# A change to a kernel

A Trainium2 kernel in raw Bass. Each change is traced through the code before it is run; then its result is given, and at the end why.

## The inputs

From the reference program:

~~~python
kernel_name = 'mk_vit_tower_d1_tok_img512_r4_c966cf'
~~~

The reference program's inputs, by name, type and shape:

~~~text
x: float32 [64, 3, 224, 224]
L0_tok_W: float32 [128, 2352]
L0_tok_b: float32 [128]
L0_tok_class_token: float32 [1, 128]
L0_tok_pos_embed: float32 [65, 128]
L0_attn_Wq: float32 [128, 128]
L0_attn_bq: float32 [128]
L0_attn_Wk: float32 [128, 128]
L0_attn_bk: float32 [128]
L0_attn_Wv: float32 [128, 128]
L0_attn_bv: float32 [128]
L0_attn_Wo: float32 [128, 128]
L0_attn_bo: float32 [128]
L0_ffn_ln_scale: float32 [128]
L0_ffn_ln_bias: float32 [128]
L0_ffn_shared_in_w: float32 [512, 128]
L0_ffn_shared_out_w: float32 [128, 256]
L0_ffn_shared_out_b: float32 [128]
L0_ffn_expert_in_w: float32 [512, 128]
L0_ffn_expert_out_weight: float32 [8, 128, 256]
L0_ffn_expert_out_bias: float32 [8, 128]
L0_ffn_group_gate_w: float32 [2, 128]
L0_ffn_expert_gate_w: float32 [8, 128]
L0_ffn_group_bias: float32 [2]
L0_ffn_expert_bias: float32 [8]
~~~

## The kernel

This version passes the check below. Parts that the changes do not touch are left out, as marked.

~~~python
from contextlib import ExitStack
import numpy as np
import concourse.bass as bass
from concourse import mybir
F32 = mybir.dt.float32
F32R = mybir.dt.float32r
ALU = mybir.AluOpType
ACT = mybir.ActivationFunctionType
AX = mybir.AxisListType
IMAGES, CHANNELS, SIDE, GRID = 64, 3, 224, 8
PATCH = SIDE // GRID
NPATCH = GRID * GRID
SEQ = NPATCH + 1
D = 128
IN_D = CHANNELS * PATCH * PATCH
NMAIN = IN_D // 128
NTAIL = IN_D - NMAIN * 128
GROUP_IMAGES = 8
GROUPS = IMAGES // GROUP_IMAGES
TOK = GROUP_IMAGES * NPATCH
TILES = TOK // 128
HEADS, DH = 8, 16
HP = HEADS // 2
H = 256
HC = H // 128
EXPERTS, EG = 8, 4
NGATE = 2 + EXPERTS
# ... lines 28 to 31 left out
C_ID, C_PAR, C_TRI, C_THR, C_HROW, C_HMASK, C_PMASK = 0, 128, 130, 146, 150, 158, 286
C_B2, C_HEAD = 302, 304
NCONST = 312
V_POS, V_TOK_B, V_BK, V_BV, V_SCALE, V_BIAS = NCONST, NCONST + 64, NCONST + 65, NCONST + 66, NCONST + 67, NCONST + 68
NCOLS = NCONST + 69
# ... lines 37 to 52 left out
        self.sem = ctx.enter_context(nc.semaphore(name))
        self.per = per
def need(engine, event, g, k=None):
    value = event.per * g + (event.per if k is None else k)
    if isinstance(value, int) and value <= 0:
        return
    engine.wait_ge(event.sem, value)
def vit_tower(nc, A, out):
    ctx = ExitStack()
    with ctx:
# ... lines 63 to 68 left out
        const = sb("const", [128, NCOLS])
# ... lines 70 to 74 left out
        w_gate = sb("w_gate", [128, NGATE])
# ... lines 76 to 81 left out
        wq, wk, wv, wo = (w_attn[:, i, :] for i in range(4))
        ident = const[:, C_ID:C_ID + 128]
        pos_t = const[:, V_POS:V_POS + NPATCH]
        tok_b, bk_col, bv_col, ln_scale, ln_bias = (const[:, v:v + 1] for v in (V_TOK_B, V_BK, V_BV, V_SCALE, V_BIAS))
        x_main = sb("x_main", [128, NMAIN, TOK])
# ... lines 87 to 103 left out
        v_bd = sb("v_bd", [128, IMAGES // 2, HP, 2, 32])
# ... lines 105 to 117 left out
        h2 = [sb(f"h2_{i}", [128, TOK]) for i in range(2)]
# ... lines 119 to 122 left out
        z_nat = sb("z_nat", [128, TOK])
        z_t = sb("z_t", [128, TOK])
        z_hi = sb("z_hi", [128, TOK], F32R)
        z_lo = sb("z_lo", [128, TOK], F32R)
        cls_scores = sb("cls_scores", [128, IMAGES // 2 * HEADS])
# ... lines 128 to 137 left out
        count = sb("count", [128, TILES, EXPERTS + 1])
# ... lines 139 to 142 left out
        count_t = sb("count_t", [EXPERTS + 1, TOK])
        silu = [sb(f"silu{i}", [128, TOK]) for i in range(2)]
# ... lines 145 to 149 left out
        y_out = sb("y_out", [128, TOK])
# ... lines 151 to 166 left out
        cc_col = sb("cc_col", [128, 1])
        v_cls_rows = sb("v_cls_rows", [128, D])
        h_cls_bo = sb("h_cls_bo", [128, D])
        tc_max0 = sb("tc_max0", [128, 4])
        tc_max = sb("tc_max", [128, 4])
        tc_shift = x_main[:, 8, 0:4 * NPATCH].rearrange("p (a m) -> p a m", m=NPATCH)
        tc_exp = x_main[:, 9, 0:4 * NPATCH].rearrange("p (a m) -> p a m", m=NPATCH)
        tc_cc = sb("tc_cc", [128, 4])
        tc_cc_exp = sb("tc_cc_exp", [128, 4])
        tc_sum = sb("tc_sum", [128, 3, 4])
        tc_prob = x_main[:, 10, 0:4 * NPATCH].rearrange("p (a m) -> p a m", m=NPATCH)
        tc_pcc = sb("tc_pcc", [128, 4])
# ... lines 179 to 184 stand in the diff
        B0 = ps("B0", [128, 512])
        B1 = ps("B1", [128, 512])
        O = ps("O", [128, 512])
        C0 = ps("C0", [128, 512])
# ... lines 189 to 193 left out
        stored = ev("stored", 32)
        acc_full, hT_done = ev("acc_full"), ev("hT_done")
# ... lines 196 to 201 left out
        ks_step, cscore_done, qn_done = ev("ks_step", 2), ev("cscore_done"), ev("qn_done")
# ... lines 203 to 207 left out
        pt_full, pt_done, pv_full = ev("pt_full", TILES), ev("pt_done", TILES), ev("pv_full", TILES)
        pcls_done, acls_done = ev("pcls_done", 2), ev("acls_done", 4)
        o1_done, attn_done = ev("o1_done", 4), ev("attn_done", 8)
        ot_full, ot_done, y_full = ev("ot_full"), ev("ot_done"), ev("y_full")
        hbo_done, h2_done = ev("hbo_done"), ev("h2_done")
        bn2_done, mv2_step = ev("bn2_done", TILES), ev("mv2_step", 6)
        var2_done, rstd2_done = ev("var2_done"), ev("rstd2_done")
        z_done, zt_full, zt_done = ev("z_done", TILES), ev("zt_full"), ev("zt_done", 2)
        zlo_done = ev("zlo_done")
        hhi_done, hlo_done = ev("hhi_done", HC), ev("hlo_done", HC)
        whi_done, wlo_done = ev("whi_done", 0), ev("wlo_done", 0)
        g_full, shift_done, rexp_done = ev("g_full"), ev("shift_done"), ev("rexp_done")
        route_step, comb_done, count_done = ev("route_step", 17), ev("comb_done"), ev("count_done")
        cnt_full, cnt_done = ev("cnt_full"), ev("cnt_done")
        ina_full, inb_full = ev("ina_full", 4), ev("inb_full", 4)
        silu_done, hid_done = ev("silu_done", 4), ev("hid_done", 4)
        sh_full, ysh_done = ev("sh_full"), ev("ysh_done")
        e_full, prod_done = ev("e_full", 2 * TILES), ev("prod_done", 2 * TILES)
# ... lines 226 to 230 left out
        tpe, tact, tdve, tpool = ev("tpe", 0), ev("tact", 0), ev("tdve", 0), ev("tpool", 0)
# ... lines 232 to 251 left out
        def has_last(g):
            return not (isinstance(g, int) and g == 0)
        def out_rows(g, b2):
            rows = out.rearrange("(g t b) n d -> g b n t d", t=TILES, b=2)
# ... lines 256 to 263 stand in the diff
        @block.sync
        def _(sp):
            def load_x(g):
                for i, (a, b) in enumerate(PIECES):
                    need(sp, x_used, g - 1, i + 1)
                    src = A["x_main"][bass.ds(g, 1), :, a:b, :].rearrange("g p j t -> (g p) j t")
                    sp.dma_start(x_main[:, a:b, :], src).then_inc(x_in[i].sem, 16)
                need(sp, acc_full, g - 1)
                src = A["x_tail"][bass.ds(g, 1), :, :].rearrange("g p t -> (g p) t")
                sp.dma_start(x_tail[:, :], src).then_inc(x_in[-1].sem, 16)
            def store(g):
                need(sp, yout_done, g)
                for b2 in range(2):
                    sp.dma_start(out_rows(g, b2), y_out[64 * b2:64 * b2 + 64, :].rearrange("n (t d) -> n t d", d=D))\
                        .then_inc(stored.sem, 16)
            load_x(0)
            load_x(1)
            for dst, src in ffn_loads:
                sp.dma_start(dst, src).then_inc(w_ffn.sem, 16)
            load_x(2)
            load_x(3)
            with sp.Fori(4, GROUPS) as g:
                store(g - 4)
                load_x(g)
# ... lines 288 to 294 stand in the diff
            mm = nc.tensor.matmul
            def transposes(dst, tiles, rows=128):
                for t, src in enumerate(tiles):
                    last = nc.tensor.transpose(dst[0:rows, t * 128:(t + 1) * 128], src, ident)
# ... lines 299 to 370 left out
            def prob_v(g, p):
# ... lines 372 to 377 left out
                for hp in range(HP):
                    c = (p % 2) * 256 + hp * 64
                    pair = v_bd[:, bass.ds(g * TILES + p, 1), hp, :, :].rearrange("p a b c -> p (a b c)")
# ... lines 381 to 398 left out
            def z_transpose(g):
                need(pe, z_done, g)
                if has_next(g):
                    need(pe, hnt_done, g + 1)
# ... lines 403 to 421 stand in the diff
                    need(pe, hid_done, g, k - 1)
                need(pe, zlo_done, g)
                for bank, first, full in ((a_bank, c * 128, ina_full), (b_bank, H + c * 128, inb_full)):
                    cols = slice(first, first + 128)
                    mm(bank[:, 0:n], w_in_hi[:, net, cols], z_hi[:, 0:n], start=True, stop=False)
                    mm(bank[:, 0:n], w_in_hi[:, net, cols], z_lo[:, 0:n], start=False, stop=False)
                    mm(bank[:, 0:n], w_in_lo[:, net, cols], z_hi[:, 0:n], start=False, stop=True)\
# ... lines 429 to 440 stand in the diff
                if t == 0:
# ... lines 442 to 448 stand in the diff
                if final:
                    last.then_inc(sh_full.sem, 1)
            def expert(g, u, rows):
                t, half = u // 2, u % 2
                if u == 0:
                    need(pe, hlo_done, g)
                elif u == 1 and not (isinstance(g, int) and g >= GROUPS - 1):
                    need(pe, sub_done, g + 1)
                elif u == 3:
                    need(pe, ysh_done, g)
                elif u >= 4:
                    need(pe, prod_done, g, u - 3)
                if isinstance(g, int) and g == GROUPS:
                    need(pe, prod_done, g - 1)
                dst = expert_bank(u)
                cols = slice(t * 128, t * 128 + rows)
                for c in range(HC):
                    w_hi, w_lo = (w[:, c, half * EG:(half + 1) * EG, :].rearrange("p e d -> p (e d)")
                                  for w in (w_eout_hi, w_eout_lo))
                    h_hi, h_lo = hidden_hi[:, c, cols], hidden_lo[:, c, cols]
                    mm(dst[0:rows, :], h_hi, w_hi, start=(c == 0), stop=False)
# ... lines 470 to 475 stand in the diff
            pe.wait_ge(hcls_step.sem, 4)
            nc.tensor.transpose(B1[:, 0:128], hn_cls[:, :], ident).then_inc(cpe.sem, 1)
# ... lines 478 to 487 left out
            nc.tensor.transpose(C0[:, 128:256], qn_cls[:, :], ident).then_inc(cpe.sem, 1)
# ... lines 489 to 492 left out
            def body(g, par):
                nxt, last = has_next(g), has_last(g)
# ... lines 495 to 504 left out
                if last:
                    if isinstance(g, int) and g == 1:
# ... lines 507 to 512 stand in the diff
                    ffn_in(g - 1, 3, TOK)
                fill(0, 1)
# ... lines 515 to 521 left out
                score(g, 2)
                fill(6, 9)
# ... lines 524 to 529 stand in the diff
                if last:
                    counts(g - 1, TILES, 128)
# ... lines 532 to 540 left out
                if last:
                    shared_out(g - 1, 2, 128, False)
                    shared_out(g - 1, 3, 128, True)
                    expert(g - 1, 0, 128)
                attn_transpose(g)
                if nxt:
                    to_natural(g + 1)
# ... lines 548 to 553 stand in the diff
                    expert(g - 1, 3, 128)
                if nxt:
                    normed_t(g + 1)
# ... lines 557 to 562 stand in the diff
                    expert(g - 1, 7, 128)
            pe.wait_ge(cdve.sem, 19)
# ... lines 565 to 608 stand in the diff
        @block.scalar
        def _(act):
            def go(dst, src, func=ACT.Copy, **kw):
                return nc.scalar.activation(dst, src, func, **kw)
            def natural(g, par):
                need(act, nat_full, g)
                need(act, h2_done, g - 2)
                go(h_nat[par][:, :], B0[:, :]).then_inc(nat_done.sem, 1)
            def normed_t(g):
                need(act, hnt_full, g)
                go(hn_t[:, :], B1[:, :]).then_inc(hnt_done.sem, 1)
            def k_plain(g):
                need(act, k_full, g)
                go(k_t[:, :], B1[:, :], ACT.Relu, bias=bk_col[:, 0:1]).then_inc(kt_done.sem, 1)
# ... lines 623 to 649 left out
            def probs_out(g, p):
# ... lines 651 to 653 left out
                go(probs_t[p % 2][:, :], prob_bank(p)[:, :]).then_inc(pt_done.sem, 1)
            def attn_out(g):
                need(act, ot_full, g)
                go(attn_t[:, :], B1[:, :]).then_inc(ot_done.sem, 1)
            def z_out(g, n):
                need(act, zt_full, g)
                need(act, inb_full, g - 1)
                for dst in (z_hi, z_t):
                    go(dst[:, 0:n], B1[:, 0:n], ACT.Identity, scale=ln_scale[:, 0:1], bias=ln_bias[:, 0:1])\
# ... lines 663 to 668 stand in the diff
                go(e_exp[0:rows, 0:2 * tiles, :], e_shift[0:rows, 0:2 * tiles, :], ACT.Exp).then_inc(rexp_done.sem, 1)
            def silus(g, k, n):
                need(act, ina_full, g, k + 1)
                if k >= 2:
# ... lines 673 to 682 stand in the diff
                    for dst, src in first_loads:
                        act.dma_start(dst, src).then_inc(w_first.sem, 16)
                elif i == 2:
                    for dst, src in row_loads:
                        act.dma_start(dst, src).then_inc(w_row.sem, 16)
            act.wait_ge(cpe.sem, 1)
            go(hn_cls_t[:, :], B1[:, 0:128]).then_inc(cact.sem, 1)
            act.wait_ge(cpe.sem, 3)
            go(k_cls_t[:, :], C0[:, 0:1]).then_inc(cact.sem, 1)
            go(qn_cls_t[:, :], C0[:, 128:129]).then_inc(cact.sem, 1)
# ... lines 693 to 700 left out
            def body(g, par):
                nxt, last = has_next(g), has_last(g)
# ... lines 703 to 711 left out
                    silus(g - 1, 3, TOK)
                exps(g, 0)
# ... lines 714 to 719 stand in the diff
                    route_exp(g - 1, TILES, 128)
                else:
                    act.wait_ge(w_ffn.sem, FFN)
                    for i in range(2):
                        go(w_in_hi[:, i], w_in_raw[i][:, :]).then_inc(whi_done.sem, 1)
# ... lines 725 to 730 stand in the diff
                probs_out(g, 3)
                attn_out(g)
# ... lines 733 to 738 stand in the diff
                        go(w_eout_hi[:, c].rearrange("p e d -> p (e d)"), w_eout_raw[c].rearrange("p a b -> p (a b)"))\
# ... lines 740 to 759 stand in the diff
            hidden_high(GROUPS, 0, IMAGES)
            hidden_high(GROUPS, 1, IMAGES)
            counts_out(GROUPS, IMAGES)
        @block.vector
        def _(dve):
            v = nc.vector
            def bcast(ap, n):
                return ap.unsqueeze(len(ap.shape)).to_broadcast(list(ap.shape) + [n])
            def moments(src, stats, m, var, scale, offset, bn_done, step, var_done, g, tiles, rows):
                r, T = slice(0, rows), slice(0, tiles)
                for t in range(tiles):
                    v.bn_stats(stats[r, t, :], src[r, t * 128:(t + 1) * 128]).then_inc(bn_done.sem, 1)
                need(dve, bn_done, g, tiles)
                v.tensor_tensor(m[r, 1, T], stats[r, T, 1], stats[r, T, 4], ALU.add).then_inc(step.sem, 1)
                v.tensor_tensor(m[r, 2, T], stats[r, T, 1], stats[r, T, 4], ALU.subtract).then_inc(step.sem, 1)
# ... lines 775 to 851 left out
            def attn_sum(g, half):
# ... lines 853 to 857 left out
                dst = attn_nat[:, 2 * half:2 * half + 2].rearrange("p a h e d -> p (a h) e d")
# ... lines 859 to 863 left out
            def residual(g, par):
                need(dve, y_full, g)
                need(dve, hbo_done, g)
                v.tensor_tensor(h2[par][:, :], B0[:, :], h_nat[par][:, :], ALU.add).then_inc(h2_done.sem, 1)
            def norm2(g, src, tiles, rows):
                need(dve, h2_done, g)
                moments(src, stats2, mv2, var2, 1.0 + LN_EPS, LN_EPS * LN_EPS, bn2_done, mv2_step, var2_done, g, tiles,
                        rows)
                need(dve, rstd2_done, g)
# ... lines 873 to 879 stand in the diff
                v.tensor_tensor(e_logit[r, 0:S].rearrange("p (t a) e -> p t (a e)", a=2), gates_ps[:, :, 2:NGATE],
                                gb[:, :, 2:NGATE], ALU.add).then_inc(route_step.sem, 1)
            def choose(g, tiles, rows):
                def chained(ins):
                    nonlocal n
                    ins.then_inc(route_step.sem, 1)
                    n += 1
                    need(dve, route_step, g, n)
                n = 2
                r, T, S = slice(0, rows), tiles, 2 * tiles
                need(dve, route_step, g, n)
                chained(v.tensor_tensor(g_sel[r, 0:T, 1], g_logit[r, 0:T, 1], g_logit[r, 0:T, 0], ALU.is_gt))
                chained(v.tensor_scalar(g_sel[r, 0:T, 0], g_sel[r, 0:T, 1], -1.0, 1.0, ALU.mult, ALU.add))
                chained(v.tensor_reduce(e_max[r, 0:S], e_logit[r, 0:S], AX.X, ALU.max))
                need(dve, rexp_done, g - 1)
                v.tensor_tensor(e_shift[r, 0:S], e_logit[r, 0:S], bcast(e_max[r, 0:S], EG), ALU.subtract)\
                    .then_inc(shift_done.sem, 1)
                lj = e_logit[r, 0:S].unsqueeze(2).to_broadcast([rows, S, EG, EG])
                ge = e_ge[r, 0:S].rearrange("p s (i j) -> p s i j", j=EG)
                chained(v.tensor_tensor(ge, lj, bcast(e_logit[r, 0:S], EG), ALU.is_ge))
                chained(v.tensor_tensor(e_ge[r, 0:S], e_ge[r, 0:S],
                                        const[r, C_TRI:C_TRI + 16].unsqueeze(1).to_broadcast([rows, S, 16]), ALU.mult))
                chained(v.tensor_reduce(e_row[r, 0:S], ge, AX.X, ALU.add))
                chained(v.tensor_reduce(e_col[r, 0:S], ge.rearrange("p s i j -> p s j i"), AX.X, ALU.add))
                chained(v.tensor_tensor(e_top[r, 0:S], e_row[r, 0:S], e_col[r, 0:S], ALU.subtract))
                chained(v.tensor_tensor(e_row[r, 0:S], e_top[r, 0:S],
                                        const[r, C_THR:C_THR + EG].unsqueeze(1).to_broadcast([rows, S, EG]), ALU.is_lt))
                cnt = count[r, 0:T, 0:EXPERTS].rearrange("p t (a e) -> p t a e", e=EG)
                need(dve, cnt_full, g - 1)
                v.tensor_tensor(cnt, e_row[r, 0:S].rearrange("p (t a) e -> p t a e", a=2), bcast(g_sel[r, 0:T], EG),
                                ALU.mult).then_inc(count_done.sem, 1)
            def weights(g, tiles, rows):
# ... lines 912 to 917 left out
                r, T, S = slice(0, rows), tiles, 2 * tiles
# ... lines 919 to 932 left out
                assert n == route_step.per, n
            def hidden_mul(g, k, n):
                net, c = k // 2, k % 2
# ... lines 936 to 948 stand in the diff
                if u == 0:
                    need(dve, comb_done, g)
                if half == 0:
                    if t >= 2:
                        need(dve, tree_done, g, t - 1)
                    else:
                        need(dve, tree_done, g - 1, t + 3)
                src = expert_bank(u)
                v.tensor_tensor(prod[t % 2][0:rows, half, :].rearrange("p (e d) -> p e d", d=D),
                                src[0:rows, :].rearrange("p (e d) -> p e d", d=D),
                                bcast(comb[0:rows, t, half * EG:(half + 1) * EG], D), ALU.mult).then_inc(prod_done.sem, 1)
# ... lines 960 to 966 stand in the diff
            v.tensor_tensor(h_cls[:, :], cls_row[:, :], pos0_row[:, :], ALU.mult).then_inc(hcls_step.sem, 1)
            v.tensor_copy(k_sel[:, 0:HEADS], const[:, C_HEAD:C_HEAD + HEADS]).then_inc(cdve.sem, 1)
# ... lines 969 to 977 left out
            v.tensor_tensor(q_cls_raw[:, :], O[:, 0:128], bq_row[:, :], ALU.add).then_inc(cdve.sem, 1)
            v.tensor_tensor(k_cls_raw[:, :], O[:, 128:256], bk_row[:, :], ALU.add).then_inc(cdve.sem, 1)
# ... lines 980 to 1000 left out
            v.tensor_tensor(cc_mul[:, :], qn_cls[:, :], k_cls[:, :], ALU.mult).then_inc(cdve.sem, 1)
            v.tensor_tensor(v_cls_rows[:, :], v_cls[:, :], const[:, C_HMASK:C_HMASK + 128], ALU.mult)\
                .then_inc(cdve.sem, 1)
            v.tensor_tensor(h_cls_bo[:, :], h_cls[:, :], bo2[:, :], ALU.add).then_inc(cdve.sem, 1)
# ... lines 1005 to 1008 left out
            v.tensor_tensor(cc_pick[:, :], cc_row[:, :], const[:, C_HROW:C_HROW + 8], ALU.mult).then_inc(cdve.sem, 1)
            dve.wait_ge(cdve.sem, 18)
            dve.wait_ge(cact.sem, 3)
            v.tensor_scalar(k_sel[:, HEADS:16], const[:, C_HEAD:C_HEAD + HEADS], qn_cls_t[:, 0:1], None, ALU.mult)\
                .then_inc(cdve.sem, 1)
# ... lines 1014 to 1019 stand in the diff
                    logits(g - 1, TILES, 128)
                q_add(g)
                q_norm(g)
                if last and has_last(g - 1):
                    output(g - 2, TILES, 128)
                if last:
                    hidden_mul(g - 1, 0, TOK)
# ... lines 1027 to 1032 stand in the diff
                if last:
# ... lines 1034 to 1039 stand in the diff
                    weights(g - 1, TILES, 128)
# ... lines 1041 to 1050 stand in the diff
                if nxt:
                    norm1(g + 1, 1 - par)
# ... lines 1053 to 1057 left out
                norm2(g, h2[par], TILES, 128)
                if last:
                    for u in range(3, 2 * TILES):
# ... lines 1061 to 1124 stand in the diff
        @block.gpsimd
        def _(pool):
# ... lines 1127 to 1130 left out
            def norm_scale2(g, tiles, rows):
                need(pool, var2_done, g)
                q.tensor_tensor(rstd2[0:rows, 0:tiles], var2[0:rows, 0:tiles], neg_half[0:rows, 0:tiles], ALU.pow)\
                    .then_inc(rstd2_done.sem, 1)
            def bias_residual(g, par):
                need(pool, nat_done, g)
                need(pool, hn_done, g)
                q.tensor_tensor(h_nat[par][:, :].rearrange("p (t d) -> p t d", d=D),
                                h_nat[par][:, :].rearrange("p (t d) -> p t d", d=D),
                                bo2[:, :].unsqueeze(1).to_broadcast([128, TILES, D]), ALU.add).then_inc(hbo_done.sem, 1)
            def class_value(g, half):
                need(pool, rec_done, g, half + 1)
                need(pool, attn_done, g - 1, 4 * half + 4)
                pair = slice(2 * half, 2 * half + 2)
                q.tensor_tensor(p_cls[half][:, :, :, :], exp_cls[:, pair],
                                row_rec[:, pair], ALU.mult).then_inc(pcls_done.sem, 1)
                need(pool, pcls_done, g, half + 1)
                for a in range(2):
                    q.tensor_tensor(attn_cls[half][:, a],
# ... lines 1150 to 1155 stand in the diff
                    q.tensor_tensor(w_in_lo[:, i], w_in_raw[i][:, :], w_in_hi[:, i].bitcast(F32), ALU.subtract)\
                        .then_inc(wlo_done.sem, 1)
# ... lines 1158 to 1163 left out
            def z_low(g, n):
                need(pool, zt_done, g)
                need(pool, inb_full, g - 1)
                q.tensor_tensor(z_lo[:, 0:n], z_t[:, 0:n], z_hi[:, 0:n].bitcast(F32), ALU.subtract)\
                    .then_inc(zlo_done.sem, 1)
# ... lines 1169 to 1172 left out
            def expert_sum(g, t, rows):
                need(pool, prod_done, g, 2 * t + 2)
                r, p = slice(0, rows), prod[t % 2]
                q.tensor_tensor(p[r, 0, :], p[r, 0, :], p[r, 1, :], ALU.add).then_inc(tree1_done.sem, 1)
                need(pool, tree1_done, g, t + 1)
                q.tensor_tensor(p[r, 0, 0:2 * D], p[r, 0, 0:2 * D], p[r, 0, 2 * D:4 * D], ALU.add)\
                    .then_inc(tree2_done.sem, 1)
                need(pool, tree2_done, g, t + 1)
                if t == 0:
                    need(pool, yout_done, g - 1)
                q.tensor_tensor(routed[r, t, :], p[r, 0, 0:D], p[r, 0, D:2 * D], ALU.add)\
                    .then_inc(tree_done.sem, 1)
# ... lines 1185 to 1190 left out
            q.tensor_scalar(cls_var[:, :], cls_mv[:, 1:2], LN_EPS, None, ALU.add).then_inc(cpow_step.sem, 1)
# ... lines 1192 to 1195 left out
            def body(g, par):
                nxt, last = has_next(g), has_last(g)
# ... lines 1198 to 1200 left out
                if last:
                    hidden_low(g - 1, 0, TOK)
# ... lines 1203 to 1208 stand in the diff
                    expert_sum(g - 1, 0, 128)
                norm_scale2(g, TILES, 128)
                if last:
                    for t in range(1, TILES):
                        expert_sum(g - 1, t, 128)
                else:
                    weights_low()
# ... lines 1216 to 1237 stand in the diff
           L0_attn_bk, L0_attn_Wv, L0_attn_bv, L0_attn_Wo, L0_attn_bo, L0_ffn_ln_scale, L0_ffn_ln_bias,
           L0_ffn_shared_in_w, L0_ffn_shared_out_w, L0_ffn_shared_out_b, L0_ffn_expert_in_w,
# ... lines 1240 to 1274 left out
    for name, a in layouts.items():
        a = np.ascontiguousarray(a)
        arrays[f"in_{name}"] = a
        A[name] = nc.dram_tensor(f"in_{name}", a.shape, mybir.dt.from_np(a.dtype), kind="ExternalInput").ap()
# ... lines 1279 to 1282 left out
~~~

## The check

Each version is built for the chip and then run in the instruction-level simulator with its race detector on. The run must end, and the outputs must be finite and agree with the reference within bounds. A version can fail by a data race, a semaphore race, a deadlock, NaN or inf, wrong values, a read of memory that it has not written, or a refusal by the build. The simulator fills memory that was never written with NaN and refuses most reads of bytes that still belong to an earlier tile. The race detector takes semaphore waits and drains, with what follows from them, as order. Queue order serves between TensorE's matmuls and transposes, except in the row-tile case below; on another engine it does not order a compute instruction's write after an earlier compute instruction's read, whatever the distance. It also counts as data races, when nothing orders them, two engines on one PSUM bank and 32-partition quadrant, reads included; two matmuls from different row tiles of one tiling mode into one bank and quadrant; and two Pool instructions in which different Q7 cores both read or both write the same 16 partitions, the cores being counted from each operand's start partition. A wait on an engine's compute instruction covers its earlier compute instructions. Most reads of SBUF or PSUM bytes last written under another tensor's name are refused, padding included.

## Change 1, to the kernel above

~~~diff
--- before.py
+++ after.py
@@ -179,6 +179,7 @@
         tc_pcc_bd = sb("tc_pcc_bd", [128, 2, 16, 2])
         tc_prob_t = sb("tc_prob_t", [128, 256])
         tc_pv = x_main[:, 0:IMAGES // 2 * D // TOK, :].rearrange("p j (a d) -> p (j a) d", d=D)
+        y_cls = x_main[:, 12, 0:D]
         tc_attn_t = sb("tc_attn_t", [128, IMAGES])
         acc = ps("acc", [128, 512])
         scores = ps("scores", [128, 2, 512])
@@ -256,8 +257,18 @@
             return rows[bass.ds(g, 1), b2, 1:SEQ, :, :].rearrange("g n t d -> (g n) t d")
         def prob_bank(p):
             return (B0, B1, B0, B0)[p]
-        def ffn_banks(k):
+        def is_class(g):
+            return isinstance(g, int) and g == GROUPS
+        def ffn_banks(g, k):
+            if is_class(g):
+                return O[:, 128 * k:128 * k + 64], O[:, 128 * k + 64:128 * k + 128]
             return (C0, C1) if k % 2 == 0 else (scores[:, 0, :], scores[:, 1, :])
+        def gate_bank(g):
+            return B0 if is_class(g) else C0
+        def count_bank(g):
+            return B0[:, 128:256] if is_class(g) else B1
+        def shared_bank(g):
+            return B0[:, 256:384] if is_class(g) else C0
         def expert_bank(u):
             return (C1, scores[:, 0, :], scores[:, 1, :], C0)[u % 4]
         block = ctx.enter_context(nc.Block())
@@ -288,7 +299,7 @@
             for g in range(GROUPS - 4, GROUPS):
                 store(g)
             need(sp, yout_done, GROUPS)
-            sp.dma_start(out[:, 0, :], y_out[0:IMAGES, 0:D]).then_inc(stored.sem, 16)
+            sp.dma_start(out[:, 0, :], y_cls[0:IMAGES, 0:D]).then_inc(stored.sem, 16)
             sp.wait_ge(stored.sem, 32 * GROUPS + 16)
         @block.tensor
         def _(pe):
@@ -403,19 +414,20 @@
                 transposes(B1, [z_nat[:, t * 128:(t + 1) * 128] for t in range(TILES)]).then_inc(zt_full.sem, 1)
             def gates(g, tiles, rows):
                 need(pe, zt_done, g)
-                need(pe, prod_done, g - 1)
+                if not is_class(g):
+                    need(pe, prod_done, g - 1)
                 for t in range(tiles):
-                    last = mm(C0[0:rows, t * NGATE:(t + 1) * NGATE], z_t[:, t * 128:t * 128 + rows], w_gate[:, :],
+                    last = mm(gate_bank(g)[0:rows, t * NGATE:(t + 1) * NGATE], z_t[:, t * 128:t * 128 + rows], w_gate[:, :],
                               start=True, stop=True)
                 last.then_inc(g_full.sem, 1)
             def ffn_in(g, k, n):
                 net, c = k // 2, k % 2
-                a_bank, b_bank = ffn_banks(k)
-                if k == 0:
+                a_bank, b_bank = ffn_banks(g, k)
+                if is_class(g):
+                    pass
+                elif k == 0:
                     need(pe, route_step, g, 2)
                     need(pe, prod_done, g - 1)
-                elif k == 1 and isinstance(g, int) and g == GROUPS:
-                    need(pe, hid_done, g - 1)
                 elif k == 1:
                     need(pe, sub_done, g)
                 else:
@@ -429,12 +441,12 @@
                         .then_inc(full.sem, 1)
             def counts(g, tiles, rows):
                 need(pe, count_done, g)
-                if isinstance(g, int) and g >= GROUPS - 1:
-                    need(pe, zt_done, g)
-                else:
+                if isinstance(g, int) and g == GROUPS - 1:
+                    need(pe, zt_done, g + 1)
+                elif not is_class(g):
                     need(pe, pt_done, g + 1, 2)
                 for t in range(tiles):
-                    last = nc.tensor.transpose(B1[0:EXPERTS + 1, t * 128:t * 128 + rows], count[0:rows, t, :],
+                    last = nc.tensor.transpose(count_bank(g)[0:EXPERTS + 1, t * 128:t * 128 + rows], count[0:rows, t, :],
                                                ident[0:rows, 0:rows])
                 last.then_inc(cnt_full.sem, 1)
             def shared_out(g, t, rows, final):
@@ -442,7 +454,7 @@
                     need(pe, hid_done, g)
                     need(pe, cnt_done, g)
                 cols = slice(t * 128, t * 128 + rows)
-                dst = C0[0:rows, t * D:(t + 1) * D]
+                dst = shared_bank(g)[0:rows, t * D:(t + 1) * D]
                 for c in range(HC):
                     mm(dst, hidden[:, c, cols], w_sout[:, c, :], start=(c == 0), stop=False)
                 last = mm(dst, count_t[:, cols], out_bias[:, :], start=False, stop=True)
@@ -470,6 +482,32 @@
                     mm(dst[0:rows, :], h_hi, w_lo, start=False, stop=False)
                     last = mm(dst[0:rows, :], h_lo, w_hi, start=False, stop=(c == HC - 1))
                 last.then_inc(e_full.sem, 1)
+            def class_scores():
+                need(pe, cscore_done, GROUPS - 1)
+                need(pe, hT_done, GROUPS - 1)
+                for half in range(2):
+                    last = nc.tensor.transpose(acc[:, half * 128:(half + 1) * 128],
+                                               cls_scores[:, half * 128:(half + 1) * 128], ident)
+                last.then_inc(tpe.sem, 1)
+            def class_probs():
+                pe.wait_ge(tdve.sem, 11)
+                for half in range(2):
+                    last = nc.tensor.transpose(acc[:, 256 + half * 128:256 + (half + 1) * 128],
+                                               tc_prob[:, 2 * half:2 * half + 2, :].rearrange("p b m -> p (b m)"), ident)
+                last.then_inc(tpe.sem, 1)
+            def class_values():
+                pe.wait_ge(tact.sem, 3)
+                pe.wait_ge(tdve.sem, 13)
+                pe.wait_ge(tpool.sem, 1)
+                mm(acc[:, 0:IMAGES], v_cls_rows[:, :], tc_pcc_bd[:, :, :, :].rearrange("p a b c -> p (a b c)"),
+                   start=True, stop=False, skip_group_check=True)
+                for pair in range(IMAGES // 2):
+                    last = mm(acc[:, 2 * pair:2 * pair + 2], tc_pv[:, pair, :], const[:, C_B2:C_B2 + 2],
+                              start=False, stop=(pair == IMAGES // 2 - 1), skip_group_check=True)
+                last.then_inc(tpe.sem, 1)
+            def class_out():
+                pe.wait_ge(tact.sem, 4)
+                mm(acc[0:IMAGES, 128:256], tc_attn_t[:, :], wo[:, :], start=True, stop=True).then_inc(tpe.sem, 1)
             patch(0, 0, 12)
             pe.wait_ge(w_first.sem, FIRST)
             pe.wait_ge(w_row.sem, ROW)
@@ -507,6 +545,8 @@
                         pe.wait_ge(wlo_done.sem, 4)
                     ffn_in(g - 1, 0, TOK)
                     ffn_in(g - 1, 1, TOK)
+                if not nxt:
+                    class_scores()
                 q_transpose(g)
                 if last:
                     ffn_in(g - 1, 2, TOK)
@@ -524,6 +564,8 @@
                 prob_transpose(g, 1)
                 fill(9, 10)
                 prob_v(g, 1)
+                if not nxt:
+                    class_probs()
                 score(g, 3)
                 fill(10, 13)
                 prob_transpose(g, 2)
@@ -548,6 +590,8 @@
                 if last:
                     expert(g - 1, 1, 128)
                 out_proj(g)
+                if not nxt:
+                    class_values()
                 if last:
                     expert(g - 1, 2, 128)
                 if last:
@@ -557,6 +601,8 @@
                 if last:
                     expert(g - 1, 4, 128)
                     expert(g - 1, 5, 128)
+                if not nxt:
+                    class_out()
                 z_transpose(g)
                 if last:
                     expert(g - 1, 6, 128)
@@ -565,44 +611,26 @@
             groups(pe, body)
             L = GROUPS - 1
             gates(L, TILES, 128)
-            need(pe, cscore_done, L)
-            for half in range(2):
-                last = nc.tensor.transpose(O[:, half * 128:(half + 1) * 128],
-                                           cls_scores[:, half * 128:(half + 1) * 128], ident)
-            last.then_inc(tpe.sem, 1)
-            ffn_in(L, 0, TOK)
-            ffn_in(L, 1, TOK)
-            ffn_in(L, 2, TOK)
-            ffn_in(L, 3, TOK)
-            pe.wait_ge(tdve.sem, 11)
-            for half in range(2):
-                last = nc.tensor.transpose(B0[:, half * 128:(half + 1) * 128],
-                                           tc_prob[:, 2 * half:2 * half + 2, :].rearrange("p b m -> p (b m)"), ident)
-            last.then_inc(tpe.sem, 1)
+            for k in range(4):
+                ffn_in(L, k, TOK)
+            need(pe, z_done, GROUPS, 1)
+            nc.tensor.transpose(B1[:, 0:IMAGES], z_nat[0:IMAGES, 0:128], ident[0:IMAGES, 0:IMAGES])\
+                .then_inc(zt_full.sem, 1)
             counts(L, TILES, 128)
             for t in range(TILES):
                 shared_out(L, t, 128, t == TILES - 1)
-            for u in range(6):
+            gates(GROUPS, 1, IMAGES)
+            for u in range(4):
                 expert(L, u, 128)
-            pe.wait_ge(tdve.sem, 14)
-            pe.wait_ge(tpool.sem, 1)
-            mm(O[:, 0:IMAGES], v_cls_rows[:, :], tc_pcc_bd[:, :, :, :].rearrange("p a b c -> p (a b c)"),
-               start=True, stop=False, skip_group_check=True)
-            for pair in range(IMAGES // 2):
-                last = mm(O[:, 2 * pair:2 * pair + 2], tc_pv[:, pair, :], const[:, C_B2:C_B2 + 2],
-                          start=False, stop=(pair == IMAGES // 2 - 1), skip_group_check=True)
-            last.then_inc(tpe.sem, 1)
+            ffn_in(GROUPS, 0, IMAGES)
+            ffn_in(GROUPS, 1, IMAGES)
+            expert(L, 4, 128)
+            ffn_in(GROUPS, 2, IMAGES)
+            ffn_in(GROUPS, 3, IMAGES)
+            expert(L, 5, 128)
+            counts(GROUPS, 1, IMAGES)
             expert(L, 6, 128)
-            pe.wait_ge(tact.sem, 4)
-            mm(B0[0:IMAGES, 0:D], tc_attn_t[:, :], wo[:, :], start=True, stop=True).then_inc(tpe.sem, 1)
             expert(L, 7, 128)
-            need(pe, z_done, GROUPS, 1)
-            nc.tensor.transpose(B1[:, 0:IMAGES], z_nat[0:IMAGES, 0:128], ident[0:IMAGES, 0:IMAGES])\
-                .then_inc(zt_full.sem, 1)
-            gates(GROUPS, 1, IMAGES)
-            for k in range(4):
-                ffn_in(GROUPS, k, IMAGES)
-            counts(GROUPS, 1, IMAGES)
             shared_out(GROUPS, 0, IMAGES, True)
             expert(GROUPS, 0, IMAGES)
             expert(GROUPS, 1, IMAGES)
@@ -663,6 +691,8 @@
                         .then_inc(zt_done.sem, 1)
             def hidden_high(g, c, n):
                 need(act, hid_done, g, HC + c + 1)
+                if is_class(g):
+                    need(act, e_full, g - 1, 2)
                 go(hidden_hi[:, c, 0:n], silu[c][:, 0:n]).then_inc(hhi_done.sem, 1)
             def route_exp(g, tiles, rows):
                 need(act, shift_done, g)
@@ -673,10 +703,10 @@
                     need(act, hid_done, g, k - 1)
                 else:
                     need(act, hlo_done, g - 1, k + 1)
-                go(silu[k % 2][:, 0:n], ffn_banks(k)[0][:, 0:n], ACT.Silu).then_inc(silu_done.sem, 1)
+                go(silu[k % 2][:, 0:n], ffn_banks(g, k)[0][:, 0:n], ACT.Silu).then_inc(silu_done.sem, 1)
             def counts_out(g, n):
                 need(act, cnt_full, g)
-                go(count_t[:, 0:n], B1[0:EXPERTS + 1, 0:n]).then_inc(cnt_done.sem, 1)
+                go(count_t[:, 0:n], count_bank(g)[0:EXPERTS + 1, 0:n]).then_inc(cnt_done.sem, 1)
             for i, (a, b) in enumerate(PIECES):
                 act.dma_start(w_patch[:, a:b, :], A["w_patch"][:, a:b, :]).then_inc(w_piece[i].sem, 16)
                 if i == 1:
@@ -714,6 +744,10 @@
                 if last:
                     hidden_high(g - 1, 0, TOK)
                 exps(g, 1)
+                if not nxt:
+                    act.wait_ge(tdve.sem, 4)
+                    go(tc_exp[:, :, :], tc_shift[:, :, :], ACT.Exp).then_inc(tact.sem, 1)
+                    go(tc_cc_exp[:, :], tc_cc[:, :], ACT.Exp).then_inc(tact.sem, 1)
                 probs_out(g, 0)
                 if last:
                     hidden_high(g - 1, 1, TOK)
@@ -725,6 +759,9 @@
                 exps(g, 2)
                 probs_out(g, 1)
                 exps(g, 3)
+                if not nxt:
+                    act.wait_ge(tpe.sem, 2)
+                    go(tc_prob_t[:, :], acc[:, 256:512]).then_inc(tact.sem, 1)
                 probs_out(g, 2)
                 if last:
                     counts_out(g - 1, TOK)
@@ -733,6 +770,9 @@
                 if nxt:
                     natural(g + 1, 1 - par)
                     normed_t(g + 1)
+                else:
+                    act.wait_ge(tpe.sem, 3)
+                    go(tc_attn_t[:, :], acc[:, 0:IMAGES]).then_inc(tact.sem, 1)
                 z_out(g, TOK)
                 if not last:
                     for c in range(HC):
@@ -740,20 +780,13 @@
                             .then_inc(whi_done.sem, 1)
             groups(act, body)
             L = GROUPS - 1
-            route_exp(L, TILES, 128)
-            act.wait_ge(tdve.sem, 4)
-            go(tc_exp[:, :, :], tc_shift[:, :, :], ACT.Exp).then_inc(tact.sem, 1)
-            go(tc_cc_exp[:, :], tc_cc[:, :], ACT.Exp).then_inc(tact.sem, 1)
             for k in range(4):
                 silus(L, k, TOK)
-            act.wait_ge(tpe.sem, 2)
-            go(tc_prob_t[:, :], B0[:, 0:256]).then_inc(tact.sem, 1)
+            z_out(GROUPS, IMAGES)
             hidden_high(L, 0, TOK)
             hidden_high(L, 1, TOK)
+            route_exp(L, TILES, 128)
             counts_out(L, TOK)
-            act.wait_ge(tpe.sem, 3)
-            go(tc_attn_t[:, :], O[:, 0:IMAGES]).then_inc(tact.sem, 1)
-            z_out(GROUPS, IMAGES)
             route_exp(GROUPS, 1, IMAGES)
             for k in range(4):
                 silus(GROUPS, k, IMAGES)
@@ -873,7 +906,7 @@
                 normalise(z_nat, src, mv2, rstd2, z_done, tiles, rows)
             def logits(g, tiles, rows):
                 r, T, S = slice(0, rows), tiles, 2 * tiles
-                gates_ps = C0[r, 0:T * NGATE].rearrange("p (t n) -> p t n", n=NGATE)
+                gates_ps = gate_bank(g)[r, 0:T * NGATE].rearrange("p (t n) -> p t n", n=NGATE)
                 gb = gate_b[r, :].unsqueeze(1).to_broadcast([rows, T, NGATE])
                 need(dve, g_full, g)
                 v.tensor_tensor(g_logit[r, 0:T], gates_ps[:, :, 0:2], gb[:, :, 0:2], ALU.add).then_inc(route_step.sem, 1)
@@ -936,13 +969,15 @@
                 need(dve, silu_done, g, k + 1)
                 need(dve, inb_full, g, k + 1)
                 dst = silu[c] if net else hidden[:, c]
-                v.tensor_tensor(dst[:, 0:n], silu[k % 2][:, 0:n], ffn_banks(k)[1][:, 0:n], ALU.mult)\
+                v.tensor_tensor(dst[:, 0:n], silu[k % 2][:, 0:n], ffn_banks(g, k)[1][:, 0:n], ALU.mult)\
                     .then_inc(hid_done.sem, 1)
             def shared_add(g, src, tiles, rows):
                 need(dve, sh_full, g)
-                need(dve, stored, g - 1)
-                v.tensor_tensor(y_out[0:rows, 0:tiles * D], C0[0:rows, 0:tiles * D], src[0:rows, 0:tiles * D], ALU.add)\
-                    .then_inc(ysh_done.sem, 1)
+                if not is_class(g):
+                    need(dve, stored, g - 1)
+                dst = y_cls if is_class(g) else y_out
+                v.tensor_tensor(dst[0:rows, 0:tiles * D], shared_bank(g)[0:rows, 0:tiles * D],
+                                src[0:rows, 0:tiles * D], ALU.add).then_inc(ysh_done.sem, 1)
             def weigh(g, u, rows):
                 t, half = u // 2, u % 2
                 need(dve, e_full, g, u + 1)
@@ -960,7 +995,8 @@
             def output(g, tiles, rows):
                 need(dve, ysh_done, g)
                 need(dve, tree_done, g, tiles)
-                v.tensor_tensor(y_out[0:rows, 0:tiles * D], y_out[0:rows, 0:tiles * D],
+                y = y_cls if is_class(g) else y_out
+                v.tensor_tensor(y[0:rows, 0:tiles * D], y[0:rows, 0:tiles * D],
                                 routed[0:rows, 0:tiles].rearrange("p t d -> p (t d)"), ALU.add).then_inc(yout_done.sem, 1)
             dve.wait_ge(w_first.sem, FIRST)
             dve.wait_ge(w_row.sem, ROW)
@@ -1014,6 +1050,40 @@
             v.tensor_reduce(cc_col[:, :], cc_pick[:, :], AX.X, ALU.add).then_inc(cdve.sem, 1)
             tokens(0)
             norm1(0, 0)
+            def class_max():
+                dve.wait_ge(tpe.sem, 1)
+                s = acc[:, 0:256].rearrange("p (a m) -> p a m", m=NPATCH)
+                v.tensor_reduce(tc_max0[:, :], s, AX.X, ALU.max).then_inc(tdve.sem, 1)
+                dve.wait_ge(tdve.sem, 1)
+                v.tensor_scalar(tc_max[:, :], tc_max0[:, :], cc_col[:, 0:1], None, ALU.max).then_inc(tdve.sem, 1)
+                dve.wait_ge(tdve.sem, 2)
+                v.tensor_tensor(tc_shift[:, :, :], s, bcast(tc_max[:, :], NPATCH), ALU.subtract)\
+                    .then_inc(tdve.sem, 1)
+                v.tensor_scalar(tc_cc[:, :], tc_max[:, :], -1.0, cc_col[:, 0:1], ALU.mult, ALU.add)\
+                    .then_inc(tdve.sem, 1)
+            def class_softmax():
+                dve.wait_ge(tact.sem, 2)
+                v.tensor_reduce(tc_sum[:, 0, :], tc_exp[:, :, :], AX.X, ALU.add).then_inc(tdve.sem, 1)
+                dve.wait_ge(tdve.sem, 5)
+                v.tensor_tensor(tc_sum[:, 1, :], tc_sum[:, 0, :], tc_cc_exp[:, :], ALU.add).then_inc(tdve.sem, 1)
+                dve.wait_ge(tdve.sem, 6)
+                v.reciprocal(tc_sum[:, 2, :], tc_sum[:, 1, :]).then_inc(tdve.sem, 1)
+                dve.wait_ge(tdve.sem, 7)
+                v.tensor_tensor(tc_pcc[:, :], tc_cc_exp[:, :], tc_sum[:, 2, :], ALU.mult).then_inc(tdve.sem, 1)
+                dve.wait_ge(tdve.sem, 8)
+                for half in range(2):
+                    v.tensor_tensor(tc_pcc_bd[:, half],
+                                    tc_pcc[:, 2 * half:2 * half + 2].unsqueeze(1).to_broadcast([128, 16, 2]),
+                                    bcast(const[:, C_PMASK:C_PMASK + 16], 2), ALU.mult).then_inc(tdve.sem, 1)
+                v.tensor_tensor(tc_prob[:, :, :], tc_exp[:, :, :], bcast(tc_sum[:, 2, :], NPATCH), ALU.mult)\
+                    .then_inc(tdve.sem, 1)
+            def class_weigh(half):
+                dve.wait_ge(tact.sem, 3)
+                pairs = slice(16 * half, 16 * half + 16)
+                v.tensor_tensor(tc_pv[0:64, pairs, :].rearrange("p a (h e d) -> p (a h) e d", e=2, d=DH),
+                                v_bd[0:64, pairs, :, 0, :].rearrange("p a h (e d) -> p (a h) e d", e=2),
+                                bcast(tc_prob_t[0:64, 128 * half:128 * half + 128]
+                                      .rearrange("p (a e) -> p a e", e=2), DH), ALU.mult).then_inc(tdve.sem, 1)
             def body(g, par):
                 nxt, last = has_next(g), has_last(g)
                 if last:
@@ -1027,6 +1097,8 @@
                     hidden_mul(g - 1, 1, TOK)
                     hidden_mul(g - 1, 2, TOK)
                     hidden_mul(g - 1, 3, TOK)
+                if not nxt:
+                    class_max()
                 row_maxes(g, 0)
                 row_maxes(g, 1)
                 row_sums(g, 0)
@@ -1034,6 +1106,8 @@
                     choose(g - 1, TILES, 128)
                 row_maxes(g, 2)
                 row_sums(g, 1)
+                if not nxt:
+                    class_softmax()
                 attn_scale(g, 0)
                 row_maxes(g, 3)
                 if last:
@@ -1041,10 +1115,14 @@
                 row_sums(g, 2)
                 attn_sum(g, 0)
                 row_sums(g, 3)
+                if not nxt:
+                    class_weigh(0)
                 attn_scale(g, 1)
                 attn_sum(g, 1)
                 if nxt:
                     tokens(g + 1)
+                else:
+                    class_weigh(1)
                 if last:
                     shared_add(g - 1, h2[1 - par], TILES, 128)
                     weigh(g - 1, 0, 128)
@@ -1061,64 +1139,34 @@
                         weigh(g - 1, u, 128)
             groups(dve, body)
             L = GROUPS - 1
+            logits(L, TILES, 128)
+            dve.wait_ge(tpe.sem, 4)
+            v.tensor_tensor(h2[0][0:IMAGES, 0:D], acc[0:IMAGES, 128:256], h_cls_bo[0:IMAGES, :], ALU.add)\
+                .then_inc(h2_done.sem, 1)
+            norm2(GROUPS, h2[0], 1, IMAGES)
+            for k in range(4):
+                hidden_mul(L, k, TOK)
+            choose(L, TILES, 128)
             output(L - 1, TILES, 128)
-            logits(L, TILES, 128)
-            choose(L, TILES, 128)
             weights(L, TILES, 128)
-            dve.wait_ge(tpe.sem, 1)
-            s = O[:, 0:256].rearrange("p (a m) -> p a m", m=NPATCH)
-            v.tensor_reduce(tc_max0[:, :], s, AX.X, ALU.max).then_inc(tdve.sem, 1)
-            dve.wait_ge(tdve.sem, 1)
-            v.tensor_scalar(tc_max[:, :], tc_max0[:, :], cc_col[:, 0:1], None, ALU.max).then_inc(tdve.sem, 1)
-            dve.wait_ge(tdve.sem, 2)
-            v.tensor_tensor(tc_shift[:, :, :], s, bcast(tc_max[:, :], NPATCH), ALU.subtract).then_inc(tdve.sem, 1)
-            v.tensor_scalar(tc_cc[:, :], tc_max[:, :], -1.0, cc_col[:, 0:1], ALU.mult, ALU.add).then_inc(tdve.sem, 1)
-            hidden_mul(L, 0, TOK)
-            dve.wait_ge(tact.sem, 2)
-            v.tensor_reduce(tc_sum[:, 0, :], tc_exp[:, :, :], AX.X, ALU.add).then_inc(tdve.sem, 1)
-            dve.wait_ge(tdve.sem, 5)
-            v.tensor_tensor(tc_sum[:, 1, :], tc_sum[:, 0, :], tc_cc_exp[:, :], ALU.add).then_inc(tdve.sem, 1)
-            dve.wait_ge(tdve.sem, 6)
-            v.reciprocal(tc_sum[:, 2, :], tc_sum[:, 1, :]).then_inc(tdve.sem, 1)
-            dve.wait_ge(tdve.sem, 7)
-            v.tensor_tensor(tc_pcc[:, :], tc_cc_exp[:, :], tc_sum[:, 2, :], ALU.mult).then_inc(tdve.sem, 1)
-            dve.wait_ge(tdve.sem, 8)
-            for half in range(2):
-                v.tensor_tensor(tc_pcc_bd[:, half],
-                                tc_pcc[:, 2 * half:2 * half + 2].unsqueeze(1).to_broadcast([128, 16, 2]),
-                                bcast(const[:, C_PMASK:C_PMASK + 16], 2), ALU.mult).then_inc(tdve.sem, 1)
-            v.tensor_tensor(tc_prob[:, :, :], tc_exp[:, :, :], bcast(tc_sum[:, 2, :], NPATCH), ALU.mult)\
-                .then_inc(tdve.sem, 1)
-            hidden_mul(L, 1, TOK)
-            hidden_mul(L, 2, TOK)
-            hidden_mul(L, 3, TOK)
-            dve.wait_ge(tact.sem, 3)
-            v.tensor_tensor(tc_pv[0:64, :, :].rearrange("p a (h d) -> p (a h) d", d=DH)[:, 0:128].rearrange("p (a e) d -> p a e d", e=2),
-                            v_bd[0:64, 0:16, :, 0, :].rearrange("p a h (e d) -> p (a h) e d", e=2),
-                            bcast(tc_prob_t[0:64, 0:128].rearrange("p (a e) -> p a e", e=2), DH), ALU.mult)\
-                .then_inc(tdve.sem, 1)
             shared_add(L, h2[1], TILES, 128)
             weigh(L, 0, 128)
             weigh(L, 1, 128)
-            v.tensor_tensor(tc_pv[0:64, :, :].rearrange("p a (h d) -> p (a h) d", d=DH)[:, 128:256].rearrange("p (a e) d -> p a e d", e=2),
-                            v_bd[0:64, 16:32, :, 0, :].rearrange("p a h (e d) -> p (a h) e d", e=2),
-                            bcast(tc_prob_t[0:64, 128:256].rearrange("p (a e) -> p a e", e=2), DH), ALU.mult)\
-                .then_inc(tdve.sem, 1)
-            v.tensor_copy(tc_sum[:, 0, :], tc_sum[:, 2, :]).then_inc(tdve.sem, 1)
-            for u in range(2, 7):
-                weigh(L, u, 128)
-            dve.wait_ge(tpe.sem, 4)
-            v.tensor_tensor(h2[0][0:IMAGES, 0:D], B0[0:IMAGES, 0:D], h_cls_bo[0:IMAGES, :], ALU.add)\
-                .then_inc(h2_done.sem, 1)
-            norm2(GROUPS, h2[0], 1, IMAGES)
-            weigh(L, 7, 128)
-            output(L, TILES, 128)
             logits(GROUPS, 1, IMAGES)
             choose(GROUPS, 1, IMAGES)
+            weigh(L, 2, 128)
+            weigh(L, 3, 128)
             weights(GROUPS, 1, IMAGES)
-            for k in range(4):
-                hidden_mul(GROUPS, k, IMAGES)
+            hidden_mul(GROUPS, 0, IMAGES)
+            hidden_mul(GROUPS, 1, IMAGES)
+            weigh(L, 4, 128)
+            hidden_mul(GROUPS, 2, IMAGES)
+            hidden_mul(GROUPS, 3, IMAGES)
+            weigh(L, 5, 128)
+            weigh(L, 6, 128)
+            weigh(L, 7, 128)
             shared_add(GROUPS, h2[0], 1, IMAGES)
+            output(L, TILES, 128)
             weigh(GROUPS, 0, IMAGES)
             weigh(GROUPS, 1, IMAGES)
             output(GROUPS, 1, IMAGES)
@@ -1150,6 +1198,14 @@
                                     p_cls[half][:, a].unsqueeze(3).to_broadcast([128, HP, 2, DH]),
                                     v_cls_hp[:, :, :].unsqueeze(2).to_broadcast([128, HP, 2, DH]), ALU.mult)\
                         .then_inc(acls_done.sem, 1)
+            def class_weigh():
+                need(pool, acls_done, GROUPS - 1)
+                pool.wait_ge(tact.sem, 3)
+                q.tensor_tensor(tc_pv[64:128, :, :].rearrange("p a (h e d) -> p (a h) e d", e=2, d=DH),
+                                v_bd[64:128, :, :, 1, :].rearrange("p a h (e d) -> p (a h) e d", e=2),
+                                tc_prob_t[64:128, :].rearrange("p (a e) -> p a e", e=2).unsqueeze(3)
+                                .to_broadcast([64, 128, 2, DH]), ALU.mult).then_inc(tpool.sem, 1)
+                pool.wait_ge(tpool.sem, 1)
             def weights_low():
                 for i in range(2):
                     pool.wait_ge(whi_done.sem, i + 1)
@@ -1203,6 +1259,8 @@
                     hidden_low(g - 1, 1, TOK)
                 class_value(g, 0)
                 class_value(g, 1)
+                if not nxt:
+                    class_weigh()
                 if nxt:
                     norm_scale1(g + 1)
                 if last:
@@ -1216,22 +1274,16 @@
             groups(pool, body)
             L = GROUPS - 1
             z_low(L, TOK)
-            pool.wait_ge(tact.sem, 3)
-            q.tensor_tensor(tc_pv[64:128, :, :].rearrange("p a (h e d) -> p (a h) e d", e=2, d=DH),
-                            v_bd[64:128, :, :, 1, :].rearrange("p a h (e d) -> p (a h) e d", e=2),
-                            tc_prob_t[64:128, :].rearrange("p (a e) -> p a e", e=2).unsqueeze(3)
-                            .to_broadcast([64, 128, 2, DH]), ALU.mult).then_inc(tpool.sem, 1)
-            pool.wait_ge(tpool.sem, 1)
+            norm_scale2(GROUPS, 1, IMAGES)
             hidden_low(L, 0, TOK)
             hidden_low(L, 1, TOK)
+            z_low(GROUPS, IMAGES)
             expert_sum(L, 0, 128)
             expert_sum(L, 1, 128)
-            expert_sum(L, 2, 128)
-            norm_scale2(GROUPS, 1, IMAGES)
-            expert_sum(L, 3, 128)
-            z_low(GROUPS, IMAGES)
             hidden_low(GROUPS, 0, IMAGES)
             hidden_low(GROUPS, 1, IMAGES)
+            expert_sum(L, 2, 128)
+            expert_sum(L, 3, 128)
             expert_sum(GROUPS, 0, IMAGES)
 OUT_SHAPE = (IMAGES, SEQ, D)
 def kernel(x, L0_tok_W, L0_tok_b, L0_tok_class_token, L0_tok_pos_embed, L0_attn_Wq, L0_attn_bq, L0_attn_Wk,
~~~

### Trace

**Step 1, the diff in order.**
- `y_cls` becomes a view of `x_main` row 12.
- Helpers are added. For group 8, `ffn_banks` gives slices of `O`, and gates, counts and shared output go to `B0` at columns 0, 128 and 256.
- Sync stores `y_cls`.
- PE: `gates`, `ffn_in`, `counts` and `shared_out` take the new banks. `ffn_in` for group 8 drops its bank waits (`pass`), and `counts` waits change.
- PE: `class_scores/probs/values/out` use `acc` instead of `O`/`B0` and move into body 7. The tail is reordered.
- ACT: `hidden_high` adds an `e_full` wait for group 8. `silus` and `counts_out` take the new banks. The class exps and copies move into body 7, and the tail is reordered.
- DVE: `logits`, `hidden_mul`, `shared_add` and `output` are redirected. `class_max/softmax/weigh` are in body 7, and the tail is reordered.
- Pool: `class_weigh` is in body 7 and the tail is reordered.

**Step 2, counts on `tdve`, `tact`, `tpe`, `tpool`.** `class_max` gives tdve 1 to 4. `class_softmax` gives 5, 6, 7, 8, then 9 and 10 (two halves), then 11. The two `class_weigh` calls give 12 and 13. PE waits 11 and then 13, which match. The removed `tensor_copy` was increment 14 and its wait went with it. ACT gives 1 and 2 (exps), 3 (`tc_prob_t`) and 4 (`tc_attn_t`). PE gives 1 to 4.

**Step 3, does `acc` collide?** `class_scores` waits `hT_done` for group 7, so the patch sum has been read. DVE reads `acc` after tpe 1. PE writes columns 256:512 after tdve 11, past both DVE reads. ACT reads after tpe 2, and PE writes 0:64 after `tact` 3. ACT reads after tpe 3, and PE writes 128:256 after `tact` 4. DVE reads after tpe 4. Every change of engine on this bank has a wait.

**Step 4, does body 7 deadlock?** `class_scores` waits `cscore_done` of group 7. The matmuls and writer behind it are in left-out lines, so its place in PE order cannot be confirmed. `class_probs` sits before `score(g, 3)` and needs tdve 11. DVE reaches that after `row_maxes(g, 2)` and `row_sums(g, 1)`, neither of which needs score 3. ACT waits tpe 2 after `exps(g, 3)`, whose score PE issues after `class_probs`. DVE `class_weigh(0)` follows `row_maxes(g, 3)`. No cycle appears in the printed lines.

**Step 5, Pool cores and views.** `class_weigh` starts at partition 64, so its cores differ from those of a 128-partition instruction. Before it stands `need(pool, acls_done, GROUPS - 1)`, value 4*7+4 = 32, which covers all earlier Pool work. After it stands `pool.wait_ge(tpool.sem, 1)`. Shapes on DVE: 16 pairs by 4 gives 64, so both sides are [64, 64, 2, 16], and the `v_bd` strides 256 and 64 merge. The writers of `v_bd` are left out.

**Step 6, `y_cls`.** `tc_pv` uses rows 0 to 7 and `tc_shift`, `tc_exp` and `tc_prob` use 8, 9 and 10, so row 12 is free. NMAIN is 2352 // 128 = 18, so row 12 exists. `shared_add` writes the row before `output` and the store read it.

**Step 7, lost wait of `output(L - 1)`.** It used to precede the write of `h2[0]`, which `shared_add(6)` reads on the same engine. Does anything still cover that read? `norm2(7)` waits `h2_done` for group 7. `gates(L)` waits `prod_done` of group 6 and DVE waits its `g_full`, which covers every DVE instruction up to the last weigh. That closes the question. `z_nat` is rewritten after the `g_full` wait, past the PE transpose of group 7.

**Step 8, B1 and `z_hi` in the tail.** The class transpose into B1 comes after `gates(L)`, which waited `zt_done` of group 7. ACT `z_out(8)` waits `inb_full` = 32, so the reads of `z_hi` are over. `counts(L)` waits `zt_done` 2*8+2 = 18 before it rewrites B1. This is ordered.

**Step 9, group 8 on `O`.** For k = 0 the slices are `O[:, 0:64]` and `O[:, 64:128]`, and for k = 1 they are 128:192 and 192:256. All eight slices lie in one 2 KiB bank across all four quadrants. Formerly the a and b outputs used different banks (C0 against C1, `scores` 0 against 1). Is PE's write of the b part ordered against ACT's read of the a part? `ffn_in` loops over `(a_bank, ..., ina_full), (b_bank, ..., inb_full)` and increments `ina_full` to 33 as soon as the a part is done. `silus(8, 0)` waits `ina_full` 33 and `hlo_done` of group 7, k+1, then reads `O[:, 0:64]`. PE meanwhile writes `O[:, 64:128]` and then, because the class branch is `pass`, all of k = 1. The columns are disjoint, but the Trainium skill's PSUM page says two engines on one bank and quadrant collide whichever columns they touch.

**Step 10, could another ACT wait order it?** The ACT queue before `silus(8, 0)` holds `counts_out(L)` and `route_exp(8)`. The latter's `shift_done` comes from `choose(8)`, which depends on `g_full` of group 8 and `cnt_full` of group 7. PE issues both before `ffn_in(8, 0)`. `hlo_done` of group 7 comes from Pool with no link to the b matmuls. Nothing orders them.

**Step 11, a second pair.** `hidden_mul(8, 0)` on DVE reads `O[:, 64:128]` after `silu_done` and `inb_full`. `silus(8, 1)` on ACT reads `O[:, 128:192]` after `ina_full` 34 and `hlo_done`. The `hid_done` wait applies only at `k >= 2`. These two reads of one bank are unordered too. `ffn_in(8, 2)` and `(8, 3)` also have no `hid_done` wait, so PE writes `O` while DVE may be reading k = 0 or 1; `expert(L, 4)` between them waits only `prod_done` of group 7, 1.

**Step 12, the packed B0 bank.** Logits read it after `g_full`, and `counts(8)` waits `count_done` of group 8, past the logits. `shared_out(8)` waits `cnt_done`, past ACT's read. The accesses alternate properly, unlike those on `O`.

**Step 13, rest of the tail.** `weights(8)` rewrites only tile 0 of `comb`, after weigh(7, 0) and (7, 1). `hidden_high(8)` waits `e_full` of group 7 up to 2, the readers of columns 0:128. `weigh(L, 4)` needs `expert_sum(L, 0)`, which Pool runs before `hidden_low(8, 0)`. No cycle is found.

**Step 14, weighing.** Data values come out right wherever the order is plain, and no printed wait forms a cycle. The missing order on bank `O` among PE writes, ACT reads and DVE reads holds on every schedule, since it is an absence of waits. The forecast is a data race by PSUM bank conflict, first between `ffn_in(GROUPS, 0)`'s b matmuls and `silus(GROUPS, 0)`.

Verdict before the run: it fails with a data race (chance of passing: 6 in 100).

### Result

The version failed with a data race.

~~~text
PsumBankConflict: PSUM bank conflict (core 0): Activation READ(O) and the earlier PE WRITE(O) both use PSUM bank 5, partitions 0-31, and nothing orders them: the earlier instruction is PE instruction #1550 and engine Activation is only synchronized with PE instructions through #1530.
Prior Instruction I-2119 :  PE Matmult out=[dt.float32@O_set+320:[[512, 128], [1, 64]]] in=[dt.float32r@z_lo_set:[[512, 128], [1, 64]], dt.float32r@w_in_hi_set+768:[[1024, 128], [1, 128]]] start_tensor_calc=False stop_tensor_calc=False tile_size=(128, 128) tile_position=(0, 0) 
Current Instruction I-2759 : ACT Activation wait:S[hlo_done]>=15 out=[dt.float32@silu0_set:[[512, 128], [1, 64]]] in=[dt.float32@O_set:[[512, 128], [1, 64]], 0, 1, 0] func=ActivationFunctionType.Silu  update:S[silu_done]++1
  F
~~~

## Trying a fix

Step 9 found this, step 11 the rest: ACT's read at O offset 0 (hlo_done>=15) is silus(8, 0); PE #1550's +320 = 128*2+64 is ffn_in(8, 2)'s b part, beyond synchronized #1530. Repair: alternate O and free acc by k, restore hid_done, and wait inb_full before Silu.

~~~diff
--- before.py
+++ after.py
@@ -262,5 +262,6 @@
         def ffn_banks(g, k):
             if is_class(g):
-                return O[:, 128 * k:128 * k + 64], O[:, 128 * k + 64:128 * k + 128]
+                bank = (O, acc)[k % 2]
+                return bank[:, 0:64], bank[:, 64:128]
             return (C0, C1) if k % 2 == 0 else (scores[:, 0, :], scores[:, 1, :])
         def gate_bank(g):
@@ -424,5 +425,5 @@
                 net, c = k // 2, k % 2
                 a_bank, b_bank = ffn_banks(g, k)
-                if is_class(g):
+                if is_class(g) and k < 2:
                     pass
                 elif k == 0:
@@ -700,4 +701,6 @@
             def silus(g, k, n):
                 need(act, ina_full, g, k + 1)
+                if is_class(g):
+                    need(act, inb_full, g, k + 1)
                 if k >= 2:
                     need(act, hid_done, g, k - 1)
~~~

Each bank now passes from PE to ACT by inb_full, to DVE by silu_done, and back to PE by hid_done 33 or 34. The earlier acc readers precede z_done of group 8, which PE has awaited. DVE reaches hidden_mul(8, 0) and (8, 1) needing only earlier experts, so no cycle appears. Left-out waits in weights and hidden_low, and tail code behind the stopped run, leave some risk; a pass is likelier. Chance of passing: 83 in 100.

The patched version passed the check.

The pass confirms that no bank conflict on `O` or `acc` remains in the simulator; the patched version was not run on a chip. The patch cures the fault. It gives up the overlap of ACT's read with the b matmuls of the same chunk, and the class FFN on `O` alone. "Step 9 found this" is right about the reader only: the writer in the message is from k = 2, which step 9 does not name. "needing only earlier experts" leaves out `silu_done` and `inb_full`, which `hidden_mul` also waits for. No hunk was tested alone.

## Why change 1 failed

The check, like the Trainium skill's PSUM page, wants an order between two engines on one bank and quadrant, whatever the columns. Before the change, `C0` and `C1`, or the two `scores` banks, kept b matmuls off ACT's bank, and `hid_done` guarded reuse at `k >= 2`. The change put all eight class slices on `O` and let `ffn_in` skip that wait for group 8, so nothing ordered the writes of `ffn_in(8, 2)` against the read of `silus(8, 0)`. By that page, overlap on a chip raises `PSUM_COLLISION` and mostly corrupts reads. Whether these accesses would overlap in time was not run.

The trace in hindsight. The forecast of a data race was right, and step 9 decided it. Step 14 says "first between `ffn_in(GROUPS, 0)`'s b matmuls and `silus(GROUPS, 0)`"; the reader is right, but the writer named by the message belongs to k = 2. Step 11 saw the missing `hid_done` wait there but named only DVE as the reader.

Counting back from #1550 gives 2 matmuls of b and 3 of a for k = 2, 6 of `expert(L, 4)`, 6 of k = 1 and 3 of b for k = 0. That leaves #1530 as the last a matmul of k = 0, if waits are not numbered, so the k = 0 b matmuls were unordered too.

Step 11's second pair, DVE on k = 0 against ACT on k = 1, is gone in the patched version, where those chunks use `O` and `acc`. Step 4 left `cscore_done` open and step 5 the `v_bd` writers, both on left-out lines. The patched version keeps both and passed.

To carry over. When outputs that had separate PSUM banks are packed into one bank, check that any two accesses to one 32-partition quadrant of that bank by different engines are ordered, two reads included, since disjoint columns give no protection.
